# A change to a kernel

A Trainium2 kernel in raw Bass for eight cores. Each change is traced through the code before it is run; then its result is given, and at the end why.

## The inputs

The reference program's inputs, by name, type and shape, before any split over the cores:

~~~text
x: float32 [4, 512, 128]
ctx_768: float32 [4, 77, 96]
mask_BxS2_bk0: bool [4, 77]
mask_BxS2_bf1: bool [4, 77]
L0_attn_A_log: float32 [64]
L0_attn_WB: float32 [64, 128]
L0_attn_WC: float32 [128, 64]
L0_attn_D: float32 [128]
L0_attn_Wg: float32 [64, 128]
L0_attn_bg: float32 [64]
L0_attn_Wout: float32 [128, 128]
L0_attn_bout: float32 [128]
L0_attn_gamma: float32 [128]
L0_attn_beta: float32 [128]
L0_xattn_Wq: float32 [128, 128]
L0_xattn_Wk: float32 [96, 128]
L0_xattn_Wv: float32 [96, 128]
L0_xattn_Wo: float32 [128, 128]
L0_ffn_k0: bool [256, 512]
L0_ffn_k1: bool [512, 512]
L0_ffn_k2: bool [512, 128]
L0_ffn_s0: float32 []
L0_ffn_s1: float32 []
L0_ffn_s2: float32 []
L1_attn_Wk: float32 [128, 128]
L1_attn_bk: float32 [128]
L1_attn_Wv: float32 [128, 128]
L1_attn_bv: float32 [128]
L1_attn_ln_g: float32 [128]
L1_attn_ln_b: float32 [128]
L1_attn_Wo: float32 [128, 128]
L1_attn_bo: float32 [128]
L1_xattn_Wq: float32 [128, 1024]
L1_xattn_Wk: float32 [96, 1024]
L1_xattn_Wv: float32 [96, 1024]
L1_xattn_Wo: float32 [1024, 128]
L1_xattn_bo: float32 [128]
L1_ffn_w_router: float32 [128, 8]
L1_ffn_wi: float32 [8, 128, 512]
L1_ffn_wo: float32 [8, 512, 128]
L2_attn_ln1_w: float32 [128]
L2_attn_ln1_b: float32 [128]
L2_attn_q_w: float32 [128, 128]
L2_attn_q_b: float32 [128]
L2_attn_k_w: float32 [128, 128]
L2_attn_k_b: float32 [128]
L2_attn_v_w: float32 [128, 128]
L2_attn_v_b: float32 [128]
L2_attn_o_w: float32 [128, 128]
L2_attn_o_b: float32 [128]
L2_attn_ln2_w: float32 [128]
L2_attn_ln2_b: float32 [128]
L2_attn_fc_w: float32 [512, 128]
L2_attn_fc_b: float32 [512]
L2_attn_proj_w: float32 [128, 512]
L2_attn_proj_b: float32 [128]
L2_xattn_ln_x_g: float32 [96]
L2_xattn_ln_x_b: float32 [96]
L2_xattn_ln_l_g: float32 [128]
L2_xattn_ln_l_b: float32 [128]
L2_xattn_qn_g: float32 [64]
L2_xattn_kn_g: float32 [64]
L2_xattn_Wq: float32 [128, 128]
L2_xattn_Wkv: float32 [256, 96]
L2_xattn_Wlkv: float32 [256, 128]
L2_xattn_Wo: float32 [128, 128]
L2_xattn_bo: float32 [128]
L2_ffn_W1: float32 [8, 128, 512]
L2_ffn_b1: float32 [8, 512]
L2_ffn_W2: float32 [8, 512, 128]
L2_ffn_b2: float32 [8, 128]
L2_ffn_Wr: float32 [128, 8]
L2_ffn_br: float32 [8]
L3_attn_w_qkv: float32 [384, 128]
L3_attn_w_r1: float32 [128, 128]
L3_attn_b_r1: float32 [128]
L3_attn_w_r2: float32 [1, 128]
L3_attn_b_r2: float32 [1]
L3_attn_w_out: float32 [128, 128]
L3_attn_b_out: float32 [128]
L3_xattn_Wq: float32 [128, 128]
L3_xattn_Wk: float32 [96, 128]
L3_xattn_Wv: float32 [96, 128]
L3_xattn_Wo: float32 [128, 128]
L3_ffn_w_gate: float32 [512, 128]
L3_ffn_w_up: float32 [512, 128]
L3_ffn_w_down: float32 [128, 512]
~~~

## The kernel

This version passes the check below. Parts that the changes do not touch are left out, as marked.

~~~python
from contextlib import ExitStack
import concourse.bass as bass
from concourse import mybir
F32 = mybir.dt.float32
BF16 = mybir.dt.bfloat16
F32R = mybir.dt.float32r
U8 = mybir.dt.uint8
I32 = mybir.dt.int32
ALU = mybir.AluOpType
ACT = mybir.ActivationFunctionType
AX = mybir.AxisListType
CORES = 8
B, T, D = 4, 512, 128
P = 128
SIGNALS = 54
NT = T // P
CTX, CD = 77, 96
H = 16
DH = D // H
DW = 64
EPS = 1e-5
# ... lines 22 to 29 left out
ALL, SERVED = (REF, OWN, REF_MATE, OWN_MATE), (REF, OWN)
# ... lines 31 to 84 left out
    def __init__(self, k, X, XT, ctxT, nt=NT):
        self.X, self.XT, self.ctxT, self.nt = X, XT, ctxT, nt
        self.L = range(len(X))
        per = 8 // len(X)
        self.ps = [k.psum[:, per * j:per * (j + 1), :] for j in self.L]
class Net:
    def __init__(self, nc, stack, dram):
        self.nc, self.stack, self.dram = nc, stack, dram
        self.w, self.loaded, self.group = {}, {}, {}
        self.layer_no = 0
        for group, columns in WEIGHTS.items():
# ... lines 96 to 110 left out
        self.psum = stack.enter_context(nc.psum_tensor("psum", [P, 8, 512], F32))
        self.X = [self.sb(f"X{j}", [P, NT, D]) for j in ALL]
        self.XT = [self.sb(f"XT{j}", [P, T]) for j in ALL]
# ... lines 114 to 120 left out
        self.half = self.sb("minus_half", [P, 4 * NT])
# ... lines 122 to 156 left out
        self.group[group] = tile
        for name, (a, b) in where.items():
            self.w[name] = tile[:, a:b]
    def signals(self, names):
        names = names.split()
        assert len(names) <= SIGNALS and len(set(names)) == len(names)
        self.turn = 1 - self.turn
        nums = sorted(s.num for s in self.sets[1 - self.turn])
        assert nums[-1] - nums[0] == len(nums) - 1
        self.nc.sync.sem_clear(range(nums[0], nums[-1] + 1))
        return dict(zip(names, self.sets[self.turn]))
    def have(self, eng, *groups):
        for group in groups:
            eng.wait_ge(self.loaded[group], 16)
# ... lines 171 to 173 left out
        return self.layer
# ... lines 175 to 181 stand in the diff
        return c.mark(ins)
    def aggregate(j):
        for t in range(tiles):
            ins = dve.bn_aggr(st[j][0:n_rows, t, 6:8], st[j][0:n_rows, t, 0:6])
        return c.mark(ins)
    taken, joined, made, n = {}, {}, {}, len(L)
    for i in range(-1 if first else 0, n + 2):
        if first and i + 1 < n:
            made[i + 1] = first(i + 1)
        if 0 <= i < n:
            if first:
                c.wait(made[i])
            taken[i] = stats(i)
        if 0 <= i - 1 < n:
            c.wait(taken[i - 1])
            joined[i - 1] = aggregate(i - 1)
# ... lines 198 to 203 stand in the diff
                ins = dve.tensor_tensor(with_eps, variance, eps, ALU.add)
            ins.then_inc(S["ln_var"], 1)
def normalise(dve, S, src, out, st, done, L, n_rows=P, tiles=NT, base=0):
    for j in L:
        dve.wait_ge(S["ln_rs"], base + j + 1)
        for t in range(tiles):
            ins = dve.tensor_scalar(out(j, t), src(j, t), st[j][0:n_rows, t, 6:7],
                                    st[j][0:n_rows, t, 9:10], ALU.subtract, ALU.mult)
        ins.then_inc(S[done], 1)
def vector_layernorm(dve, c, S, src, out, st, done, L, n_rows=P, tiles=NT, base=0, eps=None):
    variances(dve, c, S, src, st, n_rows, tiles, L, eps)
    normalise(dve, S, src, out, st, done, L, n_rows, tiles, base)
def pool_layernorm(k, pool, S, st, L, n_rows=P, tiles=NT, base=0):
    for j in L:
# ... lines 218 to 228 stand in the diff
        self.ready_from, self.tile_scale, self.y_at, self.turned = ready_from, tile_scale, y_at, turned
        self.in_sbuf, self.row, self.y_sb = in_sbuf, row, y_sb
        self.width = io.nt * P
        self.Y = ([v[:, 0:self.width].rearrange("p (t n) -> p t n", t=io.nt) for v in yT] if yT is not None else
# ... lines 233 to 237 left out
    def scalar(self, act):
        S, io = self.S, self.io
        if self.via is not None and not self.in_sbuf:
            for j in io.L:
                act.wait_ge(S[self.ready], self.ready_from + j + 1)
                act.activation(self.yT[j][:, 0:self.width], io.ps[j][:, self.via, 0:self.width], ACT.Identity,
                               bias=self.bias, scale=1.0).then_inc(S["tail_yT_sb"], 1)
# ... lines 245 to 251 stand in the diff
            for j in io.L:
                pe.wait_ge(S["tail_yT_sb"], j + 1)
                for t in range(io.nt):
                    ins = pe.transpose(io.ps[j][:, self.bank, t * P:(t + 1) * P],
                                       self.yT[j][:, t * P:(t + 1) * P], k.w["ident"])
# ... lines 257 to 266 stand in the diff
        def add(j):
            name, each, before = self.y_at
            if self.y_sb is not None:
                dve.wait_ge(S[self.y_sb[j][1]], self.y_sb[j][2])
# ... lines 271 to 285 left out
            else:
# ... lines 287 to 293 stand in the diff
                ins = dve.tensor_scalar(io.X[j][:, t, :], self.Y[j][:, t, :],
                                        self.st[j][:, t, 6:7], self.st[j][:, t, 9:10],
# ... lines 296 to 301 stand in the diff
    AT = (7, 8, 9, 10, 12)
    ROOTS = 3
    def __init__(self, k, S, st, io, y, xT):
        self.k, self.S, self.st, self.io, self.y, self.xT = k, S, st, io, y, xT
        self.width = io.nt * P
# ... lines 307 to 321 left out
    def vector(self, dve, c, j, step):
        S, io, st, Y = self.S, self.io, self.st[j], self.out
# ... lines 324 to 348 left out
        pool_layernorm(self.k, pool, self.S, self.st, [j], tiles=self.io.nt)
# ... lines 350 to 389 left out
def setup(k, raw):
    nc, w = k.nc, k.w
    S = k.signals("filled above mixed x_in xT")
    io = k.lanes(ALL)
    with k.scratch(), nc.Block(no_gpsimd_drain=True) as block:
# ... lines 395 to 433 left out
        def _(dve):
            k.have(dve, "const", "flags")
            dve.tensor_copy(k.ident16[:, :], w["ident"])
# ... lines 437 to 440 left out
            first, second = w["slot_first"], w["slot_second"]
# ... lines 442 to 458 left out
class KeyTables:
    HG = 4
    GROUPS, WIDE, SC, LC = H // HG, HG * DH, HG * CTX, len(ALL) * CTX
# ... lines 462 to 464 left out
    K_PICK = (3, 1)
# ... lines 466 to 470 left out
        self.k, self.io, self.S, self.wk, self.wv = k, io, S, wk, wv
# ... lines 472 to 481 left out
        self.V = k.tmp("ctx_values", [CTX, len(ALL), D])
        self.mover = k.tmp("mover", [CTX, self.BEFORE + CTX + self.AFTER])
    def project(self, pe):
        k, S = self.k, self.S
        pe.wait_ge(k.contexts_loaded, 16 * (4 + 2 * 2 + 1))
        k.have(pe, "ctxw")
        pe.matmul(k.psum[:, 3, 0:self.LC], self.wk, k.ctxT_all[:, :, :].rearrange("p j n -> p (j n)"), start=True,
                  stop=True).then_inc(S["prep_k"], 1)
        for j in self.io.L:
            ins = pe.matmul(k.psum[0:CTX, 7, j * P:(j + 1) * P], self.io.ctxT[j], self.wv, start=True, stop=True)
        ins.then_inc(S["prep_v"], 1)
    def copy_projected(self, act):
        k, S = self.k, self.S
# ... lines 495 to 498 left out
    def pick(self, pe):
        k, S = self.k, self.S
# ... lines 501 to 503 left out
        for g in range(self.GROUPS):
            for a in range(2):
                first = self.K_PICK[a]
# ... lines 507 to 515 left out
        k, S = self.k, self.S
# ... lines 517 to 534 left out
        k, S = self.k, self.S
# ... lines 536 to 540 left out
        k, S = self.k, self.S
# ... lines 542 to 550 left out
        k, S, table = self.k, self.S, self.table
        ident = k.w["ident"].rearrange("p (g n) -> p g n", n=self.WIDE)
# ... lines 553 to 558 left out
        pool.tensor_copy(self.mover[:, self.BEFORE:self.BEFORE + CTX], k.w["ident"][0:CTX, 0:CTX]).then_inc(S["prep_mover"], 1)
    def split(self, pool):
        S = self.S
# ... lines 562 to 567 left out
        k, S, low = self.k, self.S, 64
        pool.memset(self.VA[:, :, :, :, self.WIDE + self.HG:].rearrange("p b g j n -> p (b g j) n"), 0.0).then_inc(S["prep_zeros"], 1)
        pool.wait_ge(S["prep_zeros"], 1)
        pool.tensor_copy(self.head_of[0:low, :, :], rep(k.w["ident"][0:low, 0:H], 2, CTX)).then_inc(S["prep_zeros"], 1)
        pool.wait_ge(S["prep_zeros"], 2)
        pool.tensor_copy(self.head_of[low:P, :, :], rep(k.w["ident"][low:P, low:low + H], 2, CTX)).then_inc(S["prep_zeros"], 1)
# ... lines 574 to 584 left out
    L, ps, X, XT = io.L, io.ps, io.X, io.XT
    S = k.signals("pre gate scanned hT_ps hT h_tok hn hnT_ps hnT y step"
                  + LN_SIGNALS + TAIL_SIGNALS + KeyTables.SIGNALS)
    with k.scratch():
        st = [k.tmp(f"stats{j}", [P, NT, 10]) for j in L]
        A = k.tmp("A", [P, 1]); D1 = k.tmp("D1", [P, 1])
        pairs = range(len(L) // 2)
        rows = lambda j: slice(64 * (j % 2), 64 * (j % 2) + 64)
# ... lines 593 to 598 left out
        tail = Tail(k, S, st, io, base=len(L), bank=1, bank_x=0, y_at=("y", 1, 0), row=w["bout_row"])
# ... lines 600 to 669 left out
                dve.tensor_scalar(D1[:, :], w["D"], 1.0, None, ALU.add)
# ... lines 671 to 704 left out
def two_sweep_attention(k, io, wq, wo, group):
    nc, w = k.nc, k.w
    L, X, XT, nt = io.L, io.X, io.XT, io.nt
    T = nt * P
    HG = 4
# ... lines 710 to 712 left out
    WIDE = HG * DH
    QUARTERS = 4
    Q_PARTS = (0, 0, 1, 1)
    Q_PICK = (2, 0)
    LOW = 64
    PER = RUNS * GROUPS
    UNITS = nt * GROUPS
    LEAD = 16
    RING = 2 * GROUPS
# ... lines 722 to 725 left out
    S = k.signals("kblock_pool q_in q_ps q_high q_low q_parts2 q_parts3 picked warm "
                  "no_parts scores max high nmax_parts turned nmaxT st exp "
                  "pv taken by_token inv attn attn_ps outT step" + LN_SIGNALS + END_SIGNALS)
    prep = k.prep
    table, keys, one_head, kblock, head_of, VA = prep.table, prep.keys, prep.one_head, prep.kblock, prep.head_of, prep.VA
    bank = lambda n: k.psum[:, n, :]
# ... lines 732 to 742 left out
        j, rest = divmod(s - at, PER)
        return j - 1 if rest == 0 and 1 <= j <= len(L) else None
    def turning(s, later):
        j, rest = divmod(s - later + LEAD, PER)
        return j - 1 if rest == 0 and 1 <= j <= len(L) else None
    with k.scratch():
        st = [k.tmp(f"stats{j}", [P, nt, 10]) for j in L]
# ... lines 750 to 760 left out
        attn = k.tmp("attn", [P, nt * GROUPS, WIDE])
# ... lines 762 to 870 left out
                def project(j):
                    pe.wait_ge(S["outT"], j + 1)
                    for t in range(nt):
                        ins = pe.matmul(bank(7)[:, t * P:(t + 1) * P], outT[:, t * P:(t + 1) * P], wo, start=True, stop=True)
                    ins.then_inc(S["end_y"], 1)
# ... lines 876 to 997 left out
                    pool.tensor_scalar(nmax_parts[a][:, :, H:LOW], rep(w["ident"][:, H:LOW], 1, nt), 0.0, None,
                                       ALU.mult).then_inc(S["no_parts"], 1)
                pool.wait_ge(S["no_parts"], 2)
                for a in range(2):
                    pool.tensor_scalar(nmaxT[a][LOW:P, :], w["ident"][LOW:P, 0:1].broadcast_to([P - LOW, T]), 0.0, None,
                                       ALU.mult).then_inc(S["no_parts"], 1)
# ... lines 1004 to 1021 left out
def narrow_attention(k, io, wq, wk, wv, wo, group, mask=None):
# ... lines 1023 to 1025 left out
    L, X, XT, nt = io.L, io.X, io.XT, io.nt
    T = nt * P
    HG = 4
    SC = HG * CTX
    GROUPS = H // HG
    PER = nt * GROUPS
# ... lines 1032 to 1035 left out
    WIDE = HG * DH
    BEFORE = HG * CTX - CTX
    AFTER = RUNS * P
    R = 7
    EVERY = 3
    S = k.signals("kT_ps kT kblock kblock_pool v_ps v mover zeros placed_ps placed padded qT_ps qT mask masked scores max less exp sums inv norm pT_ps pT wv_ps outT y "
                  "yT step" + LN_SIGNALS + END_SIGNALS)
    bank = lambda n: k.psum[:, n, :]
# ... lines 1044 to 1051 left out
        j, rest = divmod(s - r, PER)
# ... lines 1053 to 1057 left out
        st = [k.tmp(f"stats{j}", [P, nt, 10]) for j in L]
        kT = k.tmp("kT", [P, len(L), CTX])
        kblock = [k.tmp(f"kblock{j}", [P, H, CTX]) for j in L]
        V = k.tmp("values", [CTX, len(L), D])
# ... lines 1062 to 1069 left out
        yT = k.tmp("yT", [P, T])
# ... lines 1071 to 1141 left out
                def project(j):
                    pe.wait_ge(S["outT"], j + 1)
                    if 1 <= j < last:
                        pe.wait_ge(S["end_done"], j)
                    pe.matmul(y_bank(j)[:, 0:T], wo, outT[:, j % 2, :], start=True, stop=True).then_inc(S["y"], 1)
# ... lines 1147 to 1224 left out
                dve.tensor_copy(mover[:, BEFORE:BEFORE + CTX], w["ident"][0:CTX, 0:CTX]).then_inc(S["mover"], 1)
# ... lines 1226 to 1279 left out
def l0_signs(k, io):
    nc, w = k.nc, k.w
    L, XT = io.L, io.XT
    PARTS = 2
    BANKS = 6
    S = k.signals("product high low low_x yT step" + LN_SIGNALS + END_SIGNALS)
    bank = lambda n: k.psum[:, n, :]
# ... lines 1287 to 1309 left out
        st = [k.tmp(f"stats{j}", [P, NT, 10]) for j in L]
        parts = {"x": k.tmp("x_parts", [P, 2, PARTS, 1, T], F32R), "h1": k.tmp("h1_parts", [P, 2, PARTS, FC, T], F32R),
                 "h2": k.tmp("h2_parts", [P, 2, PARTS, FC, T], F32R)}
        yT = k.tmp("yT", [P, T])[:, :]
# ... lines 1314 to 1395 left out
    for group in AFTER_L0:
        k.hold(group, WEIGHTS[group], P)
SIGN = [[1, 1, 1, 1], [-1, 1, -1, 1], [-1, 1, 1, -1], [-1, -1, 1, 1]]
def quaternion_product(eng, c, L, q1, q2, prod, out, conjugate, done=None):
# ... lines 1400 to 1408 left out
        both = L[first_lane:first_lane + 2]
# ... lines 1410 to 1418 left out
        for step in range(3):
# ... lines 1420 to 1431 left out
class Fold:
# ... lines 1433 to 1435 left out
    RUN = tuple(a * CTX // P for a in FIRST[:-1]) + (RUNS,)
# ... lines 1437 to 1487 left out
def l1_quaternion(k, io, fold):
    nc, w = k.nc, k.w
    L, ps, X, XT = io.L, io.ps, io.X, io.XT
    NQ = NT * D // 4
    S = k.signals("kv_ps key_in val_in sq norm2 root normed folding folded zeros spaced bound bound_pool retrieved memory memory_in n n_ps nT y "
                  "step pool_step" + LN_SIGNALS + TAIL_SIGNALS)
# ... lines 1494 to 1496 left out
        st = [k.tmp(f"stats{j}", [P, NT, 10]) for j in L]
        key = [k.tmp(f"key{j}", [P, NQ, 4]) for j in L]
        val = [k.tmp(f"val{j}", [P, NQ, 4]) for j in L]
        sq = [k.tmp(f"sq{j}", [P, NQ, 4]) for j in L]
        n2 = [k.tmp(f"n2{j}", [P, NQ]) for j in L]
        root = [k.tmp(f"root{j}", [P, NQ]) for j in L]
# ... lines 1503 to 1507 left out
        nT = [v[:, :, :].rearrange("p q c -> p (q c)") for v in sq]
        yT = [v[:, :, :].rearrange("p q c -> p (q c)") for v in val]
        half_bias = w["bo1_row"]
        tail = Tail(k, S, st, io, base=len(L), bank=0, bank_x=1, y_at=("y", 1, 0), row=half_bias, yT=yT, x_factor=2.0)
# ... lines 1512 to 1652 left out
def wide_attention(k, io, fold):
    nc, w = k.nc, k.w
    L, X, XT, nt = io.L, io.X, io.XT, io.nt
    QK, VO, RUNS, FIRST, RUN, GROUPS = fold.QK, fold.VO, fold.RUNS, fold.FIRST, fold.RUN, fold.GROUPS
# ... lines 1657 to 1659 left out
    PER = nt * GROUPS
    U = len(L) * PER
    R = PER
    EVERY = 3
    S = k.signals("padded scores max less exp sums inv norm pT_ps pT "
                  "used y yT step" + LN_SIGNALS + END_SIGNALS)
# ... lines 1666 to 1674 left out
    def ended(s, at):
        j, rest = divmod(s - at, PER)
# ... lines 1677 to 1679 left out
    def others(u):
        return u + 1 - (u + 1) // EVERY
    with k.scratch():
# ... lines 1683 to 1688 left out
        yT = k.tmp("yT", [P, T])[:, :]
# ... lines 1690 to 1693 left out
        with nc.Block(no_gpsimd_drain=True) as block:
# ... lines 1695 to 1699 left out
            def _(pe):
                k.have(pe, "const")
                def scores(u):
# ... lines 1703 to 1745 left out
            def _(act):
                k.have(act, "vec")
                for s in range(-3, U + 20):
                    u = s + 3
                    if u < U:
                        if u >= R:
                            act.wait_ge(S["pT_ps"], free(u))
                        if by_head(u):
                            act.wait_ge(S["max"], u + 1)
                            for h in range(heads_of[unit(u)[1]]):
                                ins = act.activation(prob[u % R][:, h, :], bank(u % 4)[:, h * CTX:(h + 1) * CTX], ACT.Exp,
                                                     bias=nmax[u % R][:, h:h + 1], accum_out=sums[u % R][:, h:h + 1])
# ... lines 1758 to 1774 left out
                    if j is not None:
# ... lines 1776 to 1778 left out
                        act.activation(yT, bank(6 + j % 2), ACT.Identity, bias=w["xbo1"],
                                       scale=1.0).then_inc(S["yT"], 1)
# ... lines 1781 to 1831 left out
def l1_mixture(k, io, served):
    nc, w = k.nc, k.w
    ps, X, XT, L = io.ps, io.X, io.XT, served.L
    NL, NR = len(L), len(io.L)
    NB, NBR = NL * NT, NR * NT
# ... lines 1837 to 1846 stand in the diff
        gate = k.tmp("gate", [P, NB, E])
# ... lines 1848 to 1853 left out
        hid = k.tmp("hid", [P, E, FC, NL * CAP])
# ... lines 1855 to 1861 stand in the diff
        with nc.Block(no_gpsimd_drain=True) as block:
            @block.tensor
            def _(pe):
                k.have(pe, "L1", "L1wi", "L1wo", "const")
# ... lines 1866 to 1915 left out
                for i in range(NB):
# ... lines 1917 to 1926 left out
                    ins.then_inc(S["y_tile"], 1)
# ... lines 1928 to 1933 stand in the diff
                    act.wait_ge(S["taken"], NT * (j + 1))
                    for half in range(2):
                        ins = act.activation(xin[:, half * E // 2:(half + 1) * E // 2, j, :],
                                             bank(4 * j + half)[:, 0:HALF].rearrange("p (e s) -> p e s", s=CAP),
# ... lines 1938 to 2029 left out
class ExpertRows:
# ... lines 2031 to 2082 left out
    def split_rest(self, pool):
# ... lines 2084 to 2087 left out
        pool.tensor_tensor(left, self.rest[:, :], out[:, :, 0], ALU.subtract).then_inc(S["rest_left"], 1)
        pool.wait_ge(S["rest_left"], 1)
        pool.tensor_copy(out[:, :, 1], left).then_inc(S["rest_mid"], 1)
        pool.wait_ge(S["rest_mid"], 1)
        pool.tensor_tensor(out[:, :, 2], left, out[:, :, 1], ALU.subtract).then_inc(S["rest_parts"], 1)
def l2_linear_attention(k, io):
    nc, w = k.nc, k.w
# ... lines 2095 to 2105 stand in the diff
        ez = [k.tmp(f"ez{j}", [P, NT, 2 * D]) for j in L]
        rz = [hT[j][:, 2:4, :].rearrange("p c n -> p (c n)").rearrange("p (t n) -> p t n", t=NT) for j in L]
        V = [k.tmp(f"V{j}", [P, NT, VW, H]) for j in L]
        outer = [k.tmp(f"outer{j}", [P, VW, DH, H]) for j in L]
        inner = [k.tmp(f"inner{j}", [P, H, VW, DH]) for j in L]
        kv = [k.tmp(f"kv{j}", [P, VW, DH]) for j in L]
# ... lines 2112 to 2119 stand in the diff
            a, b = SHARE[share]
            q = z[j][:, t, a * DH:b * DH].rearrange("p (h d) -> p h d", d=DH)
            return eng.tensor_tensor(inner[j][:, a:b, :, :], rep(q, 2, VW),
                                     rep(kv[j][:, :, :], 1, b - a), ALU.mult)
        table = ExpertRows(k, S)
        with nc.Block(no_gpsimd_drain=True) as block:
            @block.sync
            def _(sp):
                for group in ("L2w1", "L2w2"):
                    sp.dma_start(k.group[group][:, :], k.dram[group]).then_inc(k.loaded[group], 16)
                table.sync(sp)
                sp.wait_ge(k.b1_written, 16)
# ... lines 2132 to 2147 stand in the diff
                table.tensor(pe)
                for j in L:
                    pe.wait_ge(S["attn"], (NT - 1) * 2 + j + 1)
                    for t in range(NT):
                        ins = pe.transpose(ps[j][:, 0, t * P:(t + 1) * P], attn[j][:, t, :], w["ident"])
                    ins.then_inc(S["a_ps"], 1)
# ... lines 2154 to 2178 left out
                tail.tensor(pe)
# ... lines 2180 to 2195 stand in the diff
                    act.activation(rz[j][:, :, :], z[j][:, :, :], ACT.Relu).then_inc(S["expz"], 1)
                table.scalar(act)
                for j in L:
                    act.wait_ge(S["a_ps"], j + 1)
                    act.activation(xnT[j][:, :], ps[j][:, 0, :], ACT.Copy).then_inc(S["aT"], 1)
                for j in L:
                    act.wait_ge(S["n2_ps"], j + 1)
                    act.activation(xnT[j][:, :], ps[j][:, 0, :], ACT.Identity, bias=w["ln2_b"],
                                   scale=w["ln2_w"]).then_inc(S["n2T"], 1)
                for f in range(FC):
                    for j in L:
                        act.wait_ge(S["fc_ps"], 2 * f + j + 1)
                        act.activation(hT[j][:, f, :], ps[j][:, f % 2, :], ACT.Gelu,
                                       bias=w["fc_b"][:, f:f + 1]).then_inc(S["h"], 1)
                tail.scalar(act)
            @block.vector
# ... lines 2212 to 2222 stand in the diff
                        dve.wait_ge(S["vones"], 2)
                    for t in range(NT):
                        dve.tensor_tensor(V[j][:, t, 0:DH, :],
                                          ps[j][:, t, 2 * D:3 * D].rearrange("p (d h) -> p d h", d=DH),
                                          biases[:, 2 * D:3 * D].rearrange("p (d h) -> p d h", d=DH), ALU.add)
                for j in L:
                    dve.wait_ge(S["expz"], j + 1)
                    dve.scalar_tensor_tensor(out=z[j][:, :, :], in0=ez[j][:, :, :], scalar=1.0,
                                             in1=rz[j][:, :, :], op0=ALU.min, op1=ALU.add).then_inc(S["qk"], 1)
                for i in range(2 * NT + 1):
# ... lines 2233 to 2248 left out
                    if m >= 0:
                        c.wait(summed)
                        c.link(dve.reciprocal(rs[m % 2][:, :], o[m % 2][:, :, DH]))
                        dve.tensor_tensor(attn[m % 2][:, m // 2, :].rearrange("p (h d) -> p h d", d=DH),
                                          o[m % 2][:, :, 0:DH], rep(rs[m % 2][:, :], 2, DH),
                                          ALU.mult).then_inc(S["attn"], 1)
                n = {}
                for j in L:
                    dve.wait_ge(S["o_tok"], j + 1)
                    dve.wait_ge(S["x_ob"], j + 1)
                    n[j] = c.mark(dve.tensor_tensor(attn[j][:, :, :].rearrange("p t n -> p (t n)"),
                                                    hT[j][:, 0, :],
# ... lines 2261 to 2268 stand in the diff
            @block.gpsimd
# ... lines 2270 to 2276 stand in the diff
                    m = i - 2
                    if i == 2 * NT - 2:
                        table.split_rest(pool)
                    if m >= 0:
                        pool.wait_ge(S["kv_in"], m + 1)
# ... lines 2282 to 2284 left out
                    if i < 2 * NT:
                        t, j = i // 2, i % 2
                        pool.wait_ge(S["qk"], j + 1)
                        if i >= 2:
                            pool.wait_ge(S["kv_in"], i - 1)
                        key = z[j][:, t, D:2 * D].rearrange("p (d h) -> p d h", d=DH)
# ... lines 2291 to 2297 stand in the diff
class SortedRows:
# ... lines 2299 to 2306 left out
def l2_perceiver(k, io):
    nc, w = k.nc, k.w
# ... lines 2309 to 2315 stand in the diff
        ctx_st = [k.tmp(f"ctx_stats{j}", [CTX, 1, 10]) for j in L]
        cn = [k.tmp(f"cn{j}", [CTX, CD]) for j in L]
        cnT = [k.tmp(f"cnT{j}", [CD, CTX]) for j in L]
        xn = [k.tmp(f"xn{j}", [P, NT, D]) for j in L]
        xnT = [k.tmp(f"xnT{j}", [P, T]) for j in L]
        ckv = [k.tmp(f"ckv{j}", [CTX, 2 * D]) for j in L]
        qk = [k.tmp(f"qk{j}", [P, NT, 2 * D]) for j in L]
        V = [k.tmp(f"V{j}", [P, NT, D]) for j in L]
        sq = [k.tmp(f"sq{j}", [P, NT, 2 * D]) for j in L]
        csq = [k.tmp(f"csq{j}", [CTX, D]) for j in L]
        ss = [k.tmp(f"ss{j}", [P, 4 * NT]) for j in L]
        root = [k.tmp(f"root{j}", [P, 4 * NT]) for j in L]
# ... lines 2328 to 2335 left out
        rs = [k.tmp(f"rs{j}", [P, 2]) for j in L]
# ... lines 2337 to 2343 stand in the diff
            return j, u, u // 2, u % 2
        def take_keys(copy, j, h):
# ... lines 2346 to 2348 left out
        with nc.Block(no_gpsimd_drain=True) as block:
# ... lines 2350 to 2353 left out
                sp.dma_start(sorted_zero.dram.rearrange("(t p) n -> p t n", p=P), sorted_zero.rows).then_inc(k.zeros_written, 16)
# ... lines 2355 to 2379 stand in the diff
                    for a in range(2):
                        for t in range(NT):
                            pe.transpose(ps[j][:, a, t * P:(t + 1) * P], qk[j][:, t, a * D:(a + 1) * D], w["ident"])
                    pe.transpose(ps[j][:, 2, 0:CTX], ckv[j][:, 0:D], w["ident"][0:CTX, 0:CTX]).then_inc(S["q_ps"], 1)
                def scores(n):
# ... lines 2385 to 2434 left out
                tail.tensor(pe)
            @block.scalar
# ... lines 2437 to 2448 stand in the diff
                    act.activation(sq[j][:, :, :], ps[j][:, :, 0:2 * D], ACT.Square).then_inc(S["sq"], 1)
                    act.activation(V[j][:, :, :], ps[j][:, :, 2 * D:3 * D], ACT.Copy).then_inc(S["v"], 1)
                for j in L:
                    act.wait_ge(S["rms"], j + 1)
                    act.activation(root[j][:, :], ss[j][:, :], ACT.Sqrt).then_inc(S["root"], 1)
                act.wait_ge(S["scl"], 1)
                for j in L:
                    act.wait_ge(S["q_ps"], j + 1)
                    act.activation(qT[j][:, :], ps[j][:, 0, :], ACT.Copy, scale=qg[:, :])
                    act.wait_ge(S["zeros"], j + 1)
# ... lines 2459 to 2477 left out
                for j in L:
                    act.wait_ge(S["a_ps"], j + 1)
                    act.activation(qT[j][:, :], ps[j][:, 2, :], ACT.Copy).then_inc(S["aT"], 1)
                tail.scalar(act)
            @block.vector
# ... lines 2483 to 2493 stand in the diff
                                      ALU.add).then_inc(S["mask"], 1)
# ... lines 2495 to 2501 stand in the diff
                    dve.tensor_scalar(css[j][:, :], css[j][:, :], 1.0 / DW, 1e-16, ALU.mult,
                                      ALU.max).then_inc(S["c_rms"], 1)
                for j in L:
                    dve.wait_ge(S["inv_c"], j + 1)
                    kc = ckv[j][:, 0:D].rearrange("p (h d) -> p h d", d=DW)
                    dve.tensor_tensor(kc, kc, rep(css[j][:, :], 2, DW), ALU.mult).then_inc(S["ck"], 1)
# ... lines 2508 to 2524 left out
                for j in L:
                    c.wait(n[j])
                    n[j] = c.mark(dve.tensor_tensor(ss[j][:, :], root[j][:, :], inv[j][:, :], ALU.mult))
                heads = lambda ap: ap.rearrange("p t (h d) -> p t h d", d=DW)
                for j in L:
                    c.wait(n[j])
                    dve.wait_ge(S["v"], j + 1)
                    dve.tensor_tensor(heads(qk[j][:, :, :]), heads(ps[j][:, :, 0:2 * D]),
                                      rep(ss[j][:, :].rearrange("p (t h) -> p t h", t=NT), 3, DW),
                                      ALU.mult).then_inc(S["qk"], 1)
                for j in L:
                    dve.wait_ge(S["q_ps"], j + 1)
                    dve.wait_ge(S["zeros"], j + 1)
                    take_keys(lambda out, src, r: dve.tensor_scalar(out, src, w["kn_g"][r], None, ALU.mult), j,
                              1).then_inc(S["k_sb"], 1)
# ... lines 2540 to 2558 left out
                            dve.wait_ge(S["pv"], m - 1)
                        dve.tensor_copy(pTc[j][:, :], ps[j][0:CTX, 3, 0:P]).then_inc(S["pTc"], 1)
# ... lines 2561 to 2572 stand in the diff
                    pool.tensor_tensor(css[j][:, :], css[j][:, :], k.half[0:CTX, 0:2], ALU.pow).then_inc(S["inv_c"], 1)
                pool.memset(sorted_zero.rows, 0.0).then_inc(S["blank"], 1)
                pool.wait_ge(S["blank"], 1)
                pool.iota(sorted_zero.ids, [[P, SortedRows.TILES]], base=SortedRows.TOKENS, channel_multiplier=1).then_inc(S["blank"], 1)
                tail.gpsimd(pool)
def l2_switch(k, io, ternary):
    nc, w = k.nc, k.w
    L, ps, X, XT = io.L, io.ps, io.X, io.XT
# ... lines 2581 to 2585 left out
    RING = 6
# ... lines 2587 to 2592 left out
    UNITS = ((1, 0, NT // 2), (1, NT // 2, NT), (0, 0, NT))
# ... lines 2594 to 2599 left out
    with k.scratch():
# ... lines 2601 to 2617 left out
        half = k.tmp("half_slots", [P, 2, D])
        W1, W2, b1 = k.group["L2w1"], k.group["L2w2"], k.group["L1wi"]
        with nc.Block(no_gpsimd_drain=True) as block:
            @block.sync
            def _(sp):
# ... lines 2623 to 2627 left out
                for u, (j, a, b) in enumerate(UNITS):
                    first = (NT * j + a) * P
# ... lines 2630 to 2875 left out
def l3_attention(k, io):
# ... lines 2877 to 2880 left out
    SN = 2
    TQ = SN * P
    GROUPS, GH = 2, 4
    HH = H // 2
# ... lines 2885 to 2888 left out
    UNITS = [(g, s, b) for g in range(GROUPS) for s, b in TILES]
    PER = len(TILES)
    BLOCKS, BLOCK = 8, 64
# ... lines 2892 to 3239 left out
def l3_bitnet(k, io, ternary):
# ... lines 3241 to 3244 left out
    UNITS = 2 * NT
# ... lines 3246 to 3515 left out
~~~

## The check

Each version is built for the chip and then run in the instruction-level simulator with its race detector on. The run must end, and the outputs must be finite and agree with the reference within bounds. A version can fail by a data race, a semaphore race, a deadlock, NaN or inf, wrong values, a read of memory that it has not written, or a refusal by the build. The simulator fills memory that was never written with NaN and refuses most reads of bytes that still belong to an earlier tile. The race detector takes semaphore waits and drains, with what follows from them, as order. Queue order serves between TensorE's matmuls and transposes, except in the row-tile case below; on another engine it does not order a compute instruction's write after an earlier compute instruction's read, whatever the distance. It also counts as data races, when nothing orders them, two engines on one PSUM bank and 32-partition quadrant, reads included; two matmuls from different row tiles of one tiling mode into one bank and quadrant; and two Pool instructions in which different Q7 cores both read or both write the same 16 partitions, the cores being counted from each operand's start partition. A wait on an engine's compute instruction covers its earlier compute instructions. Most reads of SBUF or PSUM bytes last written under another tensor's name are refused, padding included.

## Change 1, to the kernel above

~~~diff
--- before.py
+++ after.py
@@ -175,7 +175,7 @@
     def tmp(self, name, shape, dtype=F32):
         return self.layer.enter_context(self.nc.sbuf_tensor(f"{name}_{self.layer_no}", shape, dtype))
 LN_SIGNALS = " ln_var ln_rs"
-def variances(dve, c, S, src, st, n_rows, tiles, L, eps=None, first=None):
+def variances(dve, c, S, src, st, n_rows, tiles, L, eps=None, first=None, twice=False):
     def stats(j):
         for t in range(tiles):
             ins = dve.bn_stats(st[j][0:n_rows, t, 0:6], src(j, t))
@@ -198,6 +198,9 @@
         if 0 <= i - 2 < n:
             c.wait(joined[i - 2])
             with_eps, variance = st[i - 2][0:n_rows, 0:tiles, 8], st[i - 2][0:n_rows, 0:tiles, 7]
+            if twice:
+                dve.tensor_scalar(st[i - 2][0:n_rows, 0:tiles, 10], variance, 1.0 + EPS, EPS * EPS, ALU.mult,
+                                  ALU.add).then_inc(S["tail_var2"], 1)
             if eps is None:
                 ins = dve.tensor_scalar(with_eps, variance, EPS, None, ALU.add)
             else:
@@ -218,11 +221,13 @@
         pool.wait_ge(S["ln_var"], base + j + 1)
         pool.tensor_tensor(st[j][0:n_rows, 0:tiles, 9], st[j][0:n_rows, 0:tiles, 8],
                            k.half[0:n_rows, 0:tiles], ALU.pow).then_inc(S["ln_rs"], 1)
+TWICE_SIGNALS = " tail_var2 tail_rs2 tail_xn tail_xn_ps"
 TAIL_SIGNALS = " tail_bias tail_yT_sb tail_y tail_x tail_xT"
 class Tail:
     def __init__(self, k, S, st, io, base=0, via=None, ready=None, bias=None, bank=3, yT=None,
                  bank_x=2, x_factor=1.0, y_scale=None, y_at=("tail_y", 1, 0), tile_scale=None, ready_from=0,
-                 turned=True, in_sbuf=False, row=None, y_sb=None):
+                 turned=True, in_sbuf=False, row=None, y_sb=None, following=None):
+        self.following = following
         self.k, self.S, self.st, self.io, self.base, self.via = k, S, st, io, base, via
         self.ready, self.bias, self.bank, self.yT = ready, bias, bank, yT
         self.bank_x, self.x_factor, self.y_scale = bank_x, x_factor, y_scale
@@ -245,7 +250,11 @@
         if self.turned:
             for j in io.L:
                 act.wait_ge(S["tail_xT"], j + 1)
-                act.activation(io.XT[j], io.ps[j][:, self.bank_x, 0:self.width], ACT.Copy)
+                if self.following is not None:
+                    gain, shift = self.following[1:]
+                    act.activation(io.XT[j], io.ps[j][:, self.bank_x, 0:self.width], ACT.Identity, bias=shift, scale=gain)
+                else:
+                    act.activation(io.XT[j], io.ps[j][:, self.bank_x, 0:self.width], ACT.Copy)
     def tensor(self, pe):
         k, S, io = self.k, self.S, self.io
         if self.via is not None:
@@ -257,10 +266,10 @@
                 ins.then_inc(S["tail_y"], 1)
         if self.turned:
             for j in io.L:
-                pe.wait_ge(S["tail_x"], j + 1)
+                pe.wait_ge(S["tail_x" if self.following is None else "tail_xn"], j + 1)
                 for t in range(io.nt):
-                    ins = pe.transpose(io.ps[j][:, self.bank_x, t * P:(t + 1) * P], io.X[j][:, t, :],
-                                       k.w["ident"])
+                    x = io.X[j][:, t, :] if self.following is None else self.following[0][j][:, t, :]
+                    ins = pe.transpose(io.ps[j][:, self.bank_x, t * P:(t + 1) * P], x, k.w["ident"])
                 ins.then_inc(S["tail_xT"], 1)
     def vector(self, dve, c):
         S, io = self.S, self.io
@@ -287,7 +296,15 @@
                 ins = dve.scalar_tensor_tensor(out=out, in0=x, scalar=self.x_factor, in1=y,
                                                op0=ALU.mult, op1=ALU.add)
             return c.mark(ins)
-        variances(dve, c, S, lambda j, t: self.Y[j][:, t, :], self.st, P, io.nt, io.L, first=add)
+        variances(dve, c, S, lambda j, t: self.Y[j][:, t, :], self.st, P, io.nt, io.L, first=add,
+                  twice=self.following is not None)
+        if self.following is not None:
+            for j in io.L:
+                dve.wait_ge(S["tail_rs2"], j + 1)
+                for t in range(io.nt):
+                    ins = dve.tensor_scalar(self.following[0][j][:, t, :], self.Y[j][:, t, :],
+                                            self.st[j][:, t, 6:7], self.st[j][:, t, 11:12], ALU.subtract, ALU.mult)
+                ins.then_inc(S["tail_xn"], 1)
         for j in io.L:
             dve.wait_ge(S["ln_rs"], self.base + j + 1)
             for t in range(io.nt):
@@ -296,6 +313,11 @@
                                         ALU.subtract, ALU.mult)
             ins.then_inc(S["tail_x"], 1)
     def gpsimd(self, pool):
+        if self.following is not None:
+            for j in self.io.L:
+                pool.wait_ge(self.S["tail_var2"], j + 1)
+                pool.tensor_tensor(self.st[j][:, :, 11], self.st[j][:, :, 10], self.k.half[:, 0:self.io.nt],
+                                   ALU.pow).then_inc(self.S["tail_rs2"], 1)
         pool_layernorm(self.k, pool, self.S, self.st, self.io.L, tiles=self.io.nt, base=self.base)
 END_SIGNALS = " end_y end_out end_x end_xT end_done"
 class LaneEnd:
@@ -1837,10 +1859,10 @@
     SL = E * CAP
     HALF = SL // 2
     S = k.signals("logits less exp masks cum disp taken xin h_ps h eo_ps eo gates gd gd2 ct_ps ct y_tile step"
-                  + LN_SIGNALS + TAIL_SIGNALS)
+                  + LN_SIGNALS + TAIL_SIGNALS + TWICE_SIGNALS)
     bank = lambda n: k.psum[:, n, :]
     with k.scratch():
-        st = [k.tmp(f"stats{j}", [P, NT, 10]) for j in L]
+        st = [k.tmp(f"stats{j}", [P, NT, 12]) for j in L]
         p = k.tmp("p", [P, NBR, E]); wk = k.tmp("wk", [P, NBR, E])
         small = k.tmp("small", [P, 4, NBR])
         mask = k.tmp("mask", [P, 2, NBR, E]); mask16 = k.tmp("mask16", [P, 2, NBR, E], BF16)
@@ -1855,7 +1877,9 @@
         room = k.group["L2w1"]
         eo = room[0:CAP, 0:NL * E * D].rearrange("p (l e n) -> p l e n", l=NL, e=E)
         ct = room[0:CAP, NL * E * D:NL * E * D + 2 * E * P].rearrange("p (a n) -> p a n", a=2)
-        tail = Tail(k, S, st, served, y_at=("y_tile", NT, 0), yT=[k.group["L2w2"][:, j * T:(j + 1) * T] for j in L])
+        xn = [k.tmp(f"xn{j}", [P, NT, D]) for j in L]
+        k.by_place = k.group["L1"][:, 3 * T:3 * T + 6 * D].rearrange("p (a n) -> p a n", a=2)
+        tail = Tail(k, S, st, served, following=(xn, w["ln1_w"], w["ln1_b"]), y_at=("y_tile", NT, 0), yT=[k.group["L2w2"][:, j * T:(j + 1) * T] for j in L])
         wi = w["wi"].rearrange("p (e f) -> p e f", e=E)
         wo = w["wo"].rearrange("p (e c n) -> p e c n", e=E, c=FC)
         late = [w["late_ref"], w["late_own"]]
@@ -1928,6 +1952,12 @@
                 tail.tensor(pe)
             @block.scalar
             def _(act):
+                k.have(act, "vec", "L2", "rows")
+                for a, packed in enumerate((w["qkv2"], w["bqkv2"])):
+                    act.activation(k.by_place[:, a, 0:D], packed[:, 0:D], ACT.Copy)
+                    for b in (1, 2):
+                        act.activation(k.by_place[:, a, b * D:(b + 1) * D].rearrange("p (d h) -> p d h", d=DH),
+                                       packed[:, b * D:(b + 1) * D].rearrange("p (h d) -> p d h", d=DH), ACT.Copy)
                 act.wait_ge(S["less"], 1)
                 act.activation(p[:, :, :], p[:, :, :], ACT.Exp).then_inc(S["exp"], 1)
                 for j in L:
@@ -2095,11 +2125,11 @@
     L, ps, X, XT = io.L, io.ps, io.X, io.XT
     VW = DH + 1
     SHARE = {"pool": (0, 10), "dve": (10, H)}
-    S = k.signals("by_place n1 n1_ps n1T qkv_ps z expz qk vones relu_b1 b2_sum others others_b1 b1_ps b1_turned rows_ps rows rest_ps rest rest_high rest_left rest_mid rest_parts kv_in kv_prod inner inner_pool attn a_ps aT x_ob o_tok x1 n2 n2_ps n2T fc_ps h "
-                  "y step" + LN_SIGNALS + TAIL_SIGNALS)
+    S = k.signals("qkv_ps z expz qk vones relu_b1 b2_sum others others_b1 b1_ps b1_turned rows_ps rows rest_ps rest rest_high rest_left rest_mid rest_parts kv_in kv_prod inner inner_pool attn a_ps aT x_ob o_tok x1 n2 n2_ps n2T fc_ps h "
+                  "y step" + LN_SIGNALS + TAIL_SIGNALS + TWICE_SIGNALS)
     with k.scratch():
         hT = [k.group["L1wi"][:, j * FC * T:(j + 1) * FC * T].rearrange("p (c n) -> p c n", c=FC) for j in L]
-        st = [k.tmp(f"stats{j}", [P, NT, 10]) for j in L]
+        st = [k.tmp(f"stats{j}", [P, NT, 12]) for j in L]
         xn = [k.tmp(f"xn{j}", [P, NT, D]) for j in L]
         xnT = [k.tmp(f"xnT{j}", [P, T]) for j in L]
         z = [k.tmp(f"z{j}", [P, NT, 2 * D]) for j in L]
@@ -2112,8 +2142,9 @@
         o = [k.tmp(f"o{j}", [P, H, VW]) for j in L]
         rs = [k.tmp(f"rs{j}", [P, H]) for j in L]
         attn = [k.tmp(f"attn{j}", [P, NT, D]) for j in L]
-        tail = Tail(k, S, st, io, base=4, bank=2, y_at=("y", 1, 0), row=w["proj_b_row"], yT=xnT)
-        weights, biases = k.tmp("qkv_weights", [P, 3 * D]), k.tmp("qkv_biases", [P, 3 * D])
+        z2 = [z[j][:, :, 0:D] for j in L]
+        tail = Tail(k, S, st, io, base=2, following=(z2, w["ln_l_g"], w["ln_l_b"]), bank=2, y_at=("y", 1, 0), row=w["proj_b_row"], yT=xnT)
+        weights, biases = k.by_place[:, 0, :], k.by_place[:, 1, :]
         x_ob = [hT[j][:, 0, :].rearrange("p (t n) -> p t n", t=NT) for j in L]
         def queries_by_sums(eng, i, share):
             t, j = i // 2, i % 2
@@ -2132,16 +2163,9 @@
             @block.tensor
             def _(pe):
                 k.have(pe, "L2", "const")
-                pe.wait_ge(S["by_place"], 2)
-                for j in L:
-                    pe.wait_ge(S["n1"], j + 1)
+                for j in L:
                     for t in range(NT):
-                        ins = pe.transpose(ps[j][:, 0, t * P:(t + 1) * P], xn[j][:, t, :], w["ident"])
-                    ins.then_inc(S["n1_ps"], 1)
-                for j in L:
-                    pe.wait_ge(S["n1T"], j + 1)
-                    for t in range(NT):
-                        ins = pe.matmul(ps[j][:, t, 0:3 * D], xnT[j][:, t * P:(t + 1) * P], weights[:, :],
+                        ins = pe.matmul(ps[j][:, t, 0:3 * D], XT[j][:, t * P:(t + 1) * P], weights[:, :],
                                         start=True, stop=True)
                     ins.then_inc(S["qkv_ps"], 1)
                 pe.wait_ge(S["qk"], 2)
@@ -2180,16 +2204,6 @@
             @block.scalar
             def _(act):
                 k.have(act, "vec", "L2", "rows")
-                for tile, packed in ((weights, w["qkv2"]), (biases, w["bqkv2"])):
-                    act.activation(tile[:, 0:D], packed[:, 0:D], ACT.Copy)
-                    for a in (1, 2):
-                        ins = act.activation(tile[:, a * D:(a + 1) * D].rearrange("p (d h) -> p d h", d=DH),
-                                             packed[:, a * D:(a + 1) * D].rearrange("p (h d) -> p d h", d=DH), ACT.Copy)
-                    ins.then_inc(S["by_place"], 1)
-                for j in L:
-                    act.wait_ge(S["n1_ps"], j + 1)
-                    act.activation(xnT[j][:, :], ps[j][:, 0, :], ACT.Identity, bias=w["ln1_b"],
-                                   scale=w["ln1_w"]).then_inc(S["n1T"], 1)
                 for j in L:
                     act.wait_ge(S["z"], j + 1)
                     act.activation(ez[j][:, :, :], z[j][:, :, :], ACT.Exp)
@@ -2212,11 +2226,9 @@
             def _(dve):
                 k.have(dve, "rows", "const")
                 c = Chain(dve, S["step"])
-                vector_layernorm(dve, c, S, lambda j, t: X[j][:, t, :], lambda j, t: xn[j][:, t, :], st, "n1", L)
                 n = {}
                 for j in L:
                     dve.wait_ge(S["qkv_ps"], j + 1)
-                    dve.wait_ge(S["by_place"], 2)
                     dve.tensor_tensor(z[j][:, :, :], ps[j][:, :, 0:2 * D], rep(biases[:, 0:2 * D], 1, NT),
                                       ALU.add).then_inc(S["z"], 1)
                     if j == 0:
@@ -2261,8 +2273,7 @@
                                                     ps[j][:, 2, :], ALU.add))
                 for j in L:
                     c.wait(n[j])
-                vector_layernorm(dve, c, S, lambda j, t: attn[j][:, t, :], lambda j, t: xn[j][:, t, :], st, "n2", L,
-                                 base=2)
+                vector_layernorm(dve, c, S, lambda j, t: attn[j][:, t, :], lambda j, t: xn[j][:, t, :], st, "n2", L)
                 for j in L:
                     dve.tensor_tensor(X[j][:, :, :], X[j][:, :, :], attn[j][:, :, :], ALU.add).then_inc(S["x1"], 1)
                 tail.vector(dve, c)
@@ -2270,7 +2281,6 @@
             def _(pool):
                 for j in L:
                     pool.memset(V[j][:, :, DH:VW, :], 1.0).then_inc(S["vones"], 1)
-                pool_layernorm(k, pool, S, st, L)
                 for j in L:
                     pool.tensor_tensor(x_ob[j], X[j][:, :, :], rep(w["o_b_row"], 1, NT), ALU.add).then_inc(S["x_ob"], 1)
                 for i in range(2 * NT + 2):
@@ -2291,7 +2301,7 @@
                         val = V[j][:, t, :, :]
                         pool.tensor_tensor(outer[j][:, :, :, :], rep(key, 1, VW), rep(val, 2, DH),
                                            ALU.mult).then_inc(S["kv_prod"], 1)
-                pool_layernorm(k, pool, S, st, L, base=2)
+                pool_layernorm(k, pool, S, st, L)
                 pool.wait_ge(S["x1"], 2)
                 tail.add_bias(pool)
                 tail.gpsimd(pool)
@@ -2309,7 +2319,7 @@
     L, ps, X, XT = io.L, io.ps, io.X, io.XT
     KEYS = T + CTX
     UNITS = 2 * NT * 2
-    S = k.signals("zeros cn n cn_ps cnT n_ps nT ckv_ps ckv qkv_ps v sq rms root inv_c c_rms qk ck q_ps q_sb k_sb scl mask scores max "
+    S = k.signals("zeros cn cn_ps cnT ckv_ps ckv qkv_ps v sq rms root inv_c c_rms qk ck q_ps q_sb k_sb scl mask scores max "
                   "exp pT_ps pT pTc pv attn a_ps aT y blank step" + LN_SIGNALS + TAIL_SIGNALS)
     with k.scratch():
         st = [k.tmp(f"stats{j}", [P, NT, 10]) for j in L]
@@ -2337,7 +2347,7 @@
         pT = [k.group["L1"][:, T + j * T:T + (j + 1) * T] for j in L]
         sorted_zero = SortedRows(k)
         pTc = [k.tmp(f"pTc{j}", [CTX, P]) for j in L]
-        tail = Tail(k, S, st, io, base=4, bank=1, y_at=("y", 1, 0), row=w["xbo2_row"], yT=xnT)
+        tail = Tail(k, S, st, io, base=2, bank=1, y_at=("y", 1, 0), row=w["xbo2_row"], yT=xnT)
         TURN, WEIGH, DIVIDE = 2, 3, 4
         def unit(n):
             j, u = n % 2, n // 2
@@ -2355,25 +2365,23 @@
             @block.tensor
             def _(pe):
                 k.have(pe, "L2", "ctxw", "const")
-                for j in L:
-                    pe.wait_ge(S["n"], j + 1)
+                def project(j):
                     for t in range(NT):
-                        ins = pe.transpose(ps[j][:, 1, t * P:(t + 1) * P], xn[j][:, t, :], w["ident"])
-                    ins.then_inc(S["n_ps"], 1)
-                for j in L:
-                    pe.wait_ge(S["cn"], j + 1)
-                    pe.transpose(ps[j][0:CD, 0, 0:CTX], cn[j][:, :], w["ident"][0:CTX, 0:CTX]).then_inc(S["cn_ps"], 1)
-                for j in L:
-                    pe.wait_ge(S["cnT"], j + 1)
-                    pe.matmul(ps[j][0:CTX, 2, 0:2 * D], cnT[j][:, :], w["xkv2"], start=True,
-                              stop=True).then_inc(S["ckv_ps"], 1)
-                for j in L:
-                    pe.wait_ge(S["nT"], j + 1)
-                    pe.wait_ge(S["ckv"], j + 1)
-                    for t in range(NT):
-                        ins = pe.matmul(ps[j][:, t, 0:3 * D], xnT[j][:, t * P:(t + 1) * P], w["xqkv2"],
+                        ins = pe.matmul(ps[j][:, t, 0:3 * D], XT[j][:, t * P:(t + 1) * P], w["xqkv2"],
                                         start=True, stop=True)
                     ins.then_inc(S["qkv_ps"], 1)
+                project(0)
+                for j in L:
+                    pe.wait_ge(S["cn"], j + 1)
+                    pe.transpose(ps[j][0:CD, 2, 3 * D:3 * D + CTX], cn[j][:, :],
+                                 w["ident"][0:CTX, 0:CTX]).then_inc(S["cn_ps"], 1)
+                project(1)
+                for j in L:
+                    pe.wait_ge(S["cnT"], j + 1)
+                    for a in range(2):
+                        ins = pe.matmul(ps[j][0:CTX, a, 3 * D:], cnT[j][:, :], w["xkv2"][:, a * D:(a + 1) * D],
+                                        start=True, stop=True)
+                    ins.then_inc(S["ckv_ps"], 1)
                 for j in L:
                     pe.wait_ge(S["qk"], j + 1)
                     pe.wait_ge(S["ck"], j + 1)
@@ -2437,12 +2445,8 @@
             def _(act):
                 k.have(act, "vec")
                 for j in L:
-                    act.wait_ge(S["n_ps"], j + 1)
-                    act.activation(xnT[j][:, :], ps[j][:, 1, :], ACT.Identity, bias=w["ln_l_b"],
-                                   scale=w["ln_l_g"]).then_inc(S["nT"], 1)
-                for j in L:
                     act.wait_ge(S["cn_ps"], j + 1)
-                    act.activation(cnT[j][:, :], ps[j][0:CD, 0, 0:CTX], ACT.Identity, bias=w["ln_x_b"][0:CD, :],
+                    act.activation(cnT[j][:, :], ps[j][0:CD, 2, 3 * D:3 * D + CTX], ACT.Identity, bias=w["ln_x_b"][0:CD, :],
                                    scale=w["ln_x_g"][0:CD, :]).then_inc(S["cnT"], 1)
                 for j in L:
                     act.wait_ge(S["qkv_ps"], j + 1)
@@ -2483,11 +2487,9 @@
             def _(dve):
                 k.have(dve, "vec")
                 c = Chain(dve, S["step"])
-                variances(dve, c, S, lambda j, t: X[j][:, t, :], st, P, NT, L)
                 variances(dve, c, S, lambda j, t: k.ctx[j][:, :], ctx_st, CTX, 1, L)
-                normalise(dve, S, lambda j, t: X[j][:, t, :], lambda j, t: xn[j][:, t, :], st, "n", L)
                 normalise(dve, S, lambda j, t: k.ctx[j][:, :], lambda j, t: cn[j][:, :], ctx_st, "cn", L, n_rows=CTX,
-                          tiles=1, base=2)
+                          tiles=1)
                 dve.tensor_scalar(qg[:, :], w["qn_g"], float(DW) ** -0.5, None, ALU.mult).then_inc(S["scl"], 1)
                 for j in L:
                     dve.tensor_scalar(mrow[j][:, :], k.maskrow0[j][:, :], FAR, -FAR, ALU.mult,
@@ -2495,7 +2497,7 @@
                 n = {}
                 for j in L:
                     dve.wait_ge(S["ckv_ps"], j + 1)
-                    dve.tensor_copy(ckv[j][:, :], ps[j][0:CTX, 2, 0:2 * D]).then_inc(S["ckv"], 1)
+                    dve.tensor_copy(ckv[j][:, :].rearrange("p (a n) -> p a n", a=2), ps[j][0:CTX, 0:2, 3 * D:]).then_inc(S["ckv"], 1)
                     dve.wait_ge(S["ckv"], j + 1)
                     c.link(dve.tensor_tensor(csq[j][:, :], ckv[j][:, 0:D], ckv[j][:, 0:D], ALU.mult))
                     c.link(dve.tensor_reduce(css[j][:, :], csq[j][:, :].rearrange("p (h d) -> p h d", d=DW), AX.X, ALU.add))
@@ -2561,12 +2563,9 @@
                 tail.vector(dve, c)
             @block.gpsimd
             def _(pool):
-                pool_layernorm(k, pool, S, st, L)
-                pool_layernorm(k, pool, S, ctx_st, L, n_rows=CTX, tiles=1, base=2)
+                pool_layernorm(k, pool, S, ctx_st, L, n_rows=CTX, tiles=1)
                 for j in L:
                     pool.memset(kT[j][:, :, :], 0.0).then_inc(S["zeros"], 1)
-                for j in L:
-                    pool.wait_ge(S["n"], j + 1)
                 tail.add_bias(pool)
                 for j in L:
                     pool.wait_ge(S["c_rms"], j + 1)
~~~

### Trace

1. The hunks in order.
 - `variances`: `twice` adds a DVE write of `st[..., 10]` and an increment of `tail_var2`.
 - `TWICE_SIGNALS`, `Tail.__init__`: four new semaphores and the `following` argument.
 - `Tail.scalar`: XT is evacuated from `bank_x` with a gain and a shift.
 - `Tail.tensor`: waits on `tail_xn` and transposes `following[0]`.
 - `Tail.vector`: waits on `tail_rs2`, reads `st` columns 6 and 11, writes the normalised tile, increments `tail_xn`.
 - `Tail.gpsimd`: column 10 to the power -1/2 into column 11.
 - `l1_mixture`: `st` is 12 wide, new `xn`, and `k.by_place` in `L1` columns 1536 to 2304, filled by ACT.
 - `l2_linear_attention`: the first layer norm, its transposes and `by_place` semaphore go; the matmuls read `XT`; base 4 becomes 2; `z2` is the tail's tile.
 - `l2_perceiver`: the layer norm of X goes; `project(0)`, context transposes into bank 2 columns 384:461, `project(1)`, context projection into banks 0 and 1 columns 384:512; ACT, DVE and Pool follow.

2. Is the doubled norm right? X = (Y-m)/sqrt(v+e), with variance v/(v+e). Normalising again gives (Y-m)/sqrt(v + e(v+e)) = (Y-m)/sqrt(v(1+e)+e²). The code has `1.0 + EPS, EPS * EPS, ALU.mult, ALU.add`, the same. The DVE reads `variance` after `c.wait(joined[i - 2])`.

3. Do the tail's waits close? Per lane the DVE raises `tail_var2`, then `ln_var`, with no wait on Pool in between. Pool does both `tail_var2` waits, writes column 11, then runs `pool_layernorm`. The DVE waits `tail_rs2` 1 and 2, then `ln_rs`. No cycle appears. Column 11 has its writer before its read, and both users that pass `following` widen `st` to 12.

4. Does the PE reach `bank_x` too early, now that it waits for `tail_xn` and not `tail_x`? Both are raised after `variances` has finished every lane's `add`, so the DVE reads that preceded `tail_x` also precede `tail_xn`. `z2` overwrites query and key bytes of `z`. Pool's and the DVE's reads of them lie before the attention results, and the DVE reaches `z2` only after waits that follow from those. That closes.

5. Mixture: ACT writes `k.by_place` after waiting for `vec`, `L2` and `rows`. The use of L1 columns 1536 to 2304 by the mixture's PE, the width of `L1` and the place where `L2` is loaded are left out, so no finding rests on them. The tile keeps the name of group L1. `xn` adds 4 KiB per partition; the total cannot be formed.

6. `l2_linear_attention`: the semaphore names are 36, plus 2, 5 and 4, which is 47, below 54. `n2` now uses `ln_rs` 1 and 2, and the tail with base 2 uses 3 and 4. Pool has one `pool_layernorm` at 0 and the tail's at 2, so the counts agree. The matmuls take XT and weights written in the preceding block. The remaining `xn` is first written by the n2 norm and `xnT` by the `aT` copy. `x_ob` no longer trails a norm, but it only reads X, and the DVE waits for it before changing X.

7. `l2_perceiver`, lane 1. With two lanes, `ps[0]` is banks 0 to 3 and `ps[1]` banks 4 to 7. The PE's order is:
 - `project(0)`: banks 0, 1, 2, 3, columns 0:384, then `qkv_ps` = 1;
 - the loop over `cn`: transpose into bank 2, `cn_ps` = 1, then into bank 6, `cn_ps` = 2;
 - `project(1)`: banks 4, 5, 6, 7, then `qkv_ps` = 2.
 ACT for j = 1 waits `cn_ps` >= 2 and reads `ps[j][0:CD, 2, 3 * D:3 * D + CTX]`, which is bank 6, partitions 0 to 95, quadrants 0 to 2. Is that read ordered with `project(1)`'s write at t = 2, on bank 6, all quadrants? `def project(j)` holds no wait at all, and the two come from the same earlier point, the second transpose. The first wait by the PE on ACT is `pe.wait_ge(S["cnT"], j + 1)`, after `project(1)`. Nothing orders them. The columns are disjoint (384:461 against 0:384), but the Trainium skill's PSUM page says that a different address in the same bank and quadrant still collides.

8. Lane 0, where `project(0)` comes before the transpose. Its ACT read of bank 2 is after `cn_ps` = 1, and `project(1)` uses other banks. That pair is clean. Next the PE passes `cnT` >= 1 and writes `ps[0][0:CTX, a, 3 * D:]`, banks 0 and 1, partitions 0 to 76. Meanwhile ACT has finished its two `cnT` instructions and waits only `act.wait_ge(S["qkv_ps"], j + 1)`, already 1 from `project(0)`. It then runs `act.activation(sq[j][:, :, :], ps[j][:, :, 0:2 * D], ACT.Square)`, reading banks 0 to 3 on all quadrants, and the copy into V, reading the same banks. Does any wait put the PE's projection before those reads? The wait on `cnT` only puts ACT's evacuation before the projection, and ACT has no wait on `ckv_ps` or `ckv` there. So TensorE writes and ACT reads of banks 0 and 1 are unordered.

9. The DVE side: `dve.tensor_copy(ckv[j]..., ps[j][0:CTX, 0:2, 3 * D:])` waits on `ckv_ps` only. ACT's `Square` on the same lane reads the same banks and quadrants 0 to 2. Read against read of two engines also collides by the PSUM page, and nothing orders these. In the old code, `pe.wait_ge(S["ckv"], j + 1)` stood before the qkv matmuls and kept the context copy ahead of `qkv_ps`; the change removes that wait.

10. Remaining places. Shapes fit: 384 + 128 = 512 columns is one bank, the copy is [77, 2, 128] on both sides, and `xkv2` is cut into two 128-column pieces. Every matmul here starts its own group, so cleared written-bits lose no partial sum. The `ctx_st` norm uses base 0 in Pool and DVE, and the tail uses base 2. Pool lost its wait on `n`, which nothing raises any more; `cn` is the first norm, raising `ln_rs` 1 and 2.

11. Weighing. Steps 7, 8 and 9 are three unordered pairs on one bank and quadrant; no schedule supplies an order for any of them. The first met is bank 6, `project(1)` against ACT's evacuation of the transposed context, or the ACT and PE pair on banks 0 and 1 just after. No deadlock shows in the printed waits, and the values would be right if the order held. Residual doubt concerns the left-out space and the L1 columns. The forecast is a data race, as PSUM bank conflicts in `l2_perceiver`.

Verdict before the run: it fails with a data race (chance of passing: 4 in 100).

### Result

The version failed with a data race.

~~~text
PsumBankConflict: PSUM bank conflict (core 0): Activation READ(psum) and the earlier PE WRITE(psum) both use PSUM bank 6, partitions 0-31, and nothing orders them: the earlier instruction is PE instruction #1581 and engine Activation is only synchronized with PE instructions through #1578.
Prior Instruction I-5705 :  PE Matmult out=[dt.float32@psum_set+3072:[[4096, 128], [1, 384]]] in=[dt.float32@in_L2_set+1536:[[2056, 128], [1, 384]], dt.float32@XT1_set+256:[[512, 128], [1, 128]]] start_tensor_calc=True stop_tensor_calc=True tile_size=(128, 128) tile_position=(0, 0) 
Current Instruction I-6076 : ACT Activation wait:S[step1_2]>=2 out=[dt.float32@cnT1_9_set:[[77, 96], [1, 77]]] in=[dt.float32@psum_set+3456:[[4096, 96], [1, 77]], dt.float32@in_vec_set+24:[[73, 96], [1, 1]], dt.float32@in_vec_set+23:[[73, 96], [1, 1]], 0] func=ActivationFunctionType.Identity  update:S[step1_3]++1
~~~

## Trying a fix

Step 7 found this pair: PE #1581 is `project(1)` at t = 2 (psum+3072, bank 6), the Activation read the `cnT` evacuation, ordered only through transpose #1578. Both projections must precede the transposes; for steps 8 and 9, `Square` must wait for `ckv`.

~~~diff
--- before.py
+++ after.py
@@ -2371,10 +2371,10 @@
                                         start=True, stop=True)
                     ins.then_inc(S["qkv_ps"], 1)
-                project(0)
+                for j in L:
+                    project(j)
                 for j in L:
                     pe.wait_ge(S["cn"], j + 1)
                     pe.transpose(ps[j][0:CD, 2, 3 * D:3 * D + CTX], cn[j][:, :],
                                  w["ident"][0:CTX, 0:CTX]).then_inc(S["cn_ps"], 1)
-                project(1)
                 for j in L:
                     pe.wait_ge(S["cnT"], j + 1)
@@ -2451,4 +2451,5 @@
                 for j in L:
                     act.wait_ge(S["qkv_ps"], j + 1)
+                    act.wait_ge(S["ckv"], j + 1)
                     act.activation(sq[j][:, :, :], ps[j][:, :, 0:2 * D], ACT.Square).then_inc(S["sq"], 1)
                     act.activation(V[j][:, :, :], ps[j][:, :, 2 * D:3 * D], ACT.Copy).then_inc(S["v"], 1)
~~~

`cn_ps` now follows both projections, so the evacuation of bank 6 is ordered after them. `ckv` follows the context matmuls and the DVE copy, so `Square` and the copy into V meet neither. No cycle appears: ACT raises `cnT` twice before it waits for `ckv`, and the DVE raises both counts of `ckv` without needing `sq` or `v` in the printed lines. The left-out lines and later layers that the first fault hid remain the main risk. Chance of passing: 83 in 100.

The patched version passed the check.

The run confirms that bank 6 is free of the conflict; it did not test the `ckv` wait alone, and the patched version was not run on a chip. The patch cures the fault and keeps the change. "Both projections must precede the transposes" is too strong: `pe.wait_ge(S["cnT"], 2)` before `project(1)` would order that pair too. It gives up the overlap of `project(1)` with lane 0's evacuation, which was clean. The overlap of `Square` with the context projection of its own lane was itself a conflict.

## Why change 1 failed

The rule that decides is the check's, by bank and 32-partition quadrant; the Trainium skill's PSUM page has the same rule. Before the change, `pe.wait_ge(S["ckv"], j + 1)` stood ahead of the qkv matmuls. The DVE raised `ckv` after the context projection, which had waited for ACT's `cnT`, so that wait covered ACT's read too. The PE's own waits on `cnT` for both lanes also stood ahead of the qkv matmuls and were enough to order the reported pair. The change moved `project(1)` ahead of them; dropping the `ckv` wait alone would not have made this fault.

A chip could be harmed too: the PSUM page reports `PSUM_COLLISION` and wrong data for colliding readers when the accesses overlap (not run).

The trace in hindsight. The forecast of a data race was right, and step 7 decided it.

Step 4 has a false detail: "`z2` overwrites query and key bytes of `z`". `z2` is `z[j][:, :, 0:D]`, the query half alone; the keys lie in `D:2 * D`. The order it claims rests partly on left-out attention lines.

Steps 8 and 9 named two further kinds of pair, on banks 0 and 1 for lane 0; the same code makes them on banks 4 and 5 for lane 1. The message does not report them. The patched version orders both with one wait on `ckv` before `Square`, but no run tested that wait apart from the move of `project(1)`. Step 5 drew no finding about L1 and space, whose lines are left out; this build reached the simulator, so space held.

To carry over. When a change moves two engines' traffic into disjoint columns of one PSUM bank and drops the waits between the phases or moves an access ahead of them, check every engine pair by bank and quadrant, including the loop that follows each removed wait.
